# A change to a kernel

A Trainium2 kernel in raw Bass. Each change is traced through the code before it is run; then its result is given, and at the end why.

## The inputs

From the reference program:

~~~python
kernel_name = 'mk_gnn_preln_d1_gnn_r8_b0e3b5'
~~~

The reference program's inputs, by name, type and shape:

~~~text
x: float32 [12500, 128]
src: int32 [212500]
dst: int32 [212500]
edge_attr_64: float32 [212500, 64]
L0_gnn_u: float32 [64, 16]
L0_gnn_W1: float32 [193, 256]
L0_gnn_b1: float32 [256]
L0_gnn_g1: float32 [256]
L0_gnn_be1: float32 [256]
L0_gnn_W2: float32 [385, 385]
L0_gnn_b2: float32 [385]
L0_gnn_g2: float32 [385]
L0_gnn_be2: float32 [385]
L0_gnn_W3: float32 [385, 128]
L0_gnn_b3: float32 [128]
~~~

## The kernel

This version passes the check below. Parts that the changes do not touch are left out, as marked.

~~~python
from contextlib import ExitStack
import concourse.bass as bass
from concourse import mybir
F32, I32, U32, BF16 = mybir.dt.float32, mybir.dt.int32, mybir.dt.uint32, mybir.dt.bfloat16
ALU, ACT, AX = mybir.AluOpType, mybir.ActivationFunctionType, mybir.AxisListType
P = 128
EPS = 1e-5
WIN = 128
GT = 4
GE = GT * P
EA_GROUPS = 4
EA_SLOTS = 3
M_SLOTS = 7
Q_SLOTS = 3
M2_SLOTS = 6
SEL_SLOTS = 3
SG = 3
SPAN = 32
EB = SG * P
HALF = GE // 2
NODE_SLOTS = 3
X_GROUPS = 18
X_FIRST = 8
ROW_SLOTS = 4
SMALLEST = 1e-20
def ceil_div(a, b):
    return -(-a // b)
def build(nc, x, src_main, src_tail, dst_main, dst_tail, dst, ea_main, ea_tail, W1, b1, g1, be1, W2, b2, g2, be2, W3, b3, out):
    N, NF = x.shape
    EF, E = ea_tail.shape[0], dst.shape[0]
    L = W1.shape[1]
    D2 = W2.shape[0]
    assert NF == P and L == 2 * P and D2 == NF + L + 1
    KC = D2 // P
    GF = E // GE
    TAIL = E - GF * GE
    assert 0 < TAIL <= P and src_main.shape[1] == GF * GT and 2 * EF == P
    NG = GF + 1
    TCOLS = GF * GT + 1
    BN_ = 4 * P
    EW = max(TCOLS, 3 * BN_)
    NH = ceil_div(N, P)
    NPAD = max(N + WIN, NH * P, 12628)
    NB = ceil_div(N, BN_)
    XL = 2
    NXL = ceil_div(NB, XL)
    FULL_S = GF // SG
    NS = FULL_S + 1
    assert GF == SG * FULL_S + 1 and GT * SPAN == P
    GC = ceil_div(GT * NS, P)
    EAU = ceil_div(GF, EA_GROUPS)
    assert NH <= P and KC == 3 and NB >= 2
    RANGE, TURN, SEND, BACK = 1, 3, 5, 9
    def block_nodes(b):
        return min(BN_, N - b * BN_)
    def tiles_of(b):
        return [(t, b * BN_ + t * P, min(P, N - b * BN_ - t * P)) for t in range(ceil_div(block_nodes(b), P))]
    def halves(b):
        return ceil_div(len(tiles_of(b)), 2)
    def groups_of(s):
        return range(s * SG, min(NG, (s + 1) * SG))
    def tiles_of_set(s):
        return sum(tiles(g) for g in groups_of(s))
    def tiles(g):
        return GT if g < GF else 1
    def rows(g):
        return P if g < GF else TAIL
    SET_NODES = N * SG * GE
    def first_set(b):
        return max(0, b * BN_ * E // SET_NODES - 2)
    def last_set(b):
        return min(NS, ceil_div((b + 1) * BN_ * E, SET_NODES) + 1) if b < NB - 1 else NS
# ... lines 73 to 75 left out
    LAST = due[-1] + 10
    PRODUCT_STEP = (8, 9, 11, 12, 14, 15, 17, 18, 20)
    ROW_SET = (4, 7, 7)
# ... lines 79 to 91 left out
    P1_d = nc.dram_tensor("P1_d", (N, L), F32, kind="Internal").ap()
    m_d = nc.dram_tensor("m_d", (NG, P, GT * L), F32, kind="Internal").ap()
    range_d = nc.dram_tensor("range_d", (2 * GC, P), F32, kind="Internal").ap()
    with ExitStack() as ctx:
        def sb(name, shape, dt=F32):
            return ctx.enter_context(nc.sbuf_tensor(name, shape, dt))
        def sem(name):
            return ctx.enter_context(nc.semaphore(name))
        sums = sb("sums", [P, 2, NPAD])
        nodes = sb("nodes", [P, NH * P])
        late = sb("late", [P, 1024 * M2_SLOTS + 6 * L + SG * P])
        spare = sb("spare", [P, BN_])
        mid = sb("mid", [P, 5 * L])
# ... lines 105 to 108 left out
        def n1_rows(c, b):
            n, c0 = block_nodes(b), b * BN_
            if c:
                return plane[c][:, c0:c0 + n]
            return sums[:, 0, c0 - BN_:c0 - BN_ + n] if b else spare[:, 0:n]
        taken = [1024 * (M_SLOTS + Q_SLOTS + EA_SLOTS)]
        def early(cols, parts=P):
            a = taken[0]
            taken[0] += cols
            assert taken[0] <= 2 * NPAD
            return flat[0:parts, a:a + cols]
# ... lines 120 to 135 left out
        at = 3 * EW
# ... lines 137 to 151 left out
        at += P // 2
        assert at <= 1024 * M2_SLOTS + 6 * L and 3 * EW <= 1024 * M2_SLOTS
        late_end = at
        MEAN, EX2, VAR, SD, RS, A = range(6)
        C, INV, NEGT = EX2, VAR, SD
        at = 1024 * M2_SLOTS
        bn_row = late[:, at:at + 6 * L].rearrange("p (s f) -> p s f", f=L)
        m2_s = [late[:, 1024 * i:1024 * i + 1024] for i in range(M2_SLOTS)]
        sel = late[:, at:at + SEL_SLOTS * SG * P].rearrange("p (s t w) -> p s t w", s=SEL_SLOTS, w=SPAN)
        at += SEL_SLOTS * SG * P
# ... lines 162 to 167 left out
        fb_sel = late[:, 1024:1024 + GT * P].rearrange("p (k w) -> p k w", k=GT)
        assert 1024 + GT * P <= EW
        totals = mid[:, 0:2 * L]
        pick = mid[:, 2 * L:3 * L].rearrange("p (i q) -> p i q", i=2)
        g1_bc, be1_bc = mid[:, 3 * L:4 * L], mid[:, 4 * L:5 * L]
        slot_s = mid[:, 0:2 * L].rearrange("p (s f) -> p s f", s=2)
        scale_bc = mid[:, 3 * L:5 * L]
        x_n = [late[:, BN_ * i:BN_ * (i + 1)].rearrange("p (t f) -> p t f", t=4) for i in range(NODE_SLOTS)]
        o_n = [late[:, BN_ * (3 + i):BN_ * (4 + i)].rearrange("p (t f) -> p t f", t=4) for i in range(NODE_SLOTS)]
        ident = sb("ident", [P, P])
        iota = sb("iota", [P, P])
        ones = sb("ones", [P, P])
        eps = sb("eps", [P, 1])
        bcol = sb("bcol", [P, 1])
        W2s = sb("W2s", [P, 3, D2])
# ... lines 183 to 195 left out
        sgn = early(L)
# ... lines 197 to 215 left out
        wide_i = sb("wide_i", [1, 1], I32)
        a_col = sb("a_col", [P, 2])
        t_col = sb("t_col", [P, 2])
        cnt_s = sb("cnt_s", [NH, 2, P])
        bn2_st = sb("bn2_st", [P, KC, NB, 6])
        bn2_mv = sb("bn2_mv", [P, KC + 1, 2])
        bn2 = sb("bn2", [P, 4, KC + 1])
        fb_hi, fb_lo, fb_eq = sb("fb_hi", [P, GT]), sb("fb_lo", [P, GT]), sb("fb_eq", [P, GT])
        fb_w, fb_t = sb("fb_w", [P, 1]), sb("fb_t", [P, 1])
        psum = ctx.enter_context(nc.psum_tensor("psum", [P, 8, 512], F32))
        ps_m = [psum[:, 2 * i:2 * i + 2, :].rearrange("p a b -> p (a b)") for i in range(2)]
        ps_tot, ps_cnt, ps_col = psum[:, 4, :], psum[:, 5, :], psum[:, 6, :]
        ps_sum, ps_sq = psum[:, 0, :], psum[:, 2, :]
        ps_slot = [psum[:, i, 0:L] for i in range(2)]
        ps_seg = psum[:, 2, 0:2 * WIN]
        ps_bc = psum[:, 3, :]
        ps_odd, ps_bias = psum[:, 6, 0:P], psum[:, 6, 0:KC + 1]
        ps_n = [psum[:, 4 + i, :] for i in range(2)]
        ps_T = psum[:, 7, 0:L]
# ... lines 235 to 237 left out
        s_wp = sem("s_wp")
# ... lines 239 to 259 left out
        s_eam = sem("s_eam")
        s_m = sem("s_m")
        s_q = sem("s_q")
        s_hot = sem("s_hot")
        s_cnt = sem("s_cnt")
        s_st = sem("s_st")
        s_pick, s_tot, s_fin = sem("s_pick"), sem("s_tot"), sem("s_fin")
        s_eat = sem("s_eat")
        s_mw = [sem(f"s_mw{i}") for i in range(M_SLOTS)]
        s_var = sem("s_var")
        s_sd = sem("s_sd")
        s_row = sem("s_row")
        s_col = sem("s_col")
        s_cnts = sem("s_cnts")
        s_acol = sem("s_acol")
        s_tcol = sem("s_tcol")
        s_pad = sem("s_pad")
        s_w2 = sem("s_w2")
# ... lines 278 to 283 left out
        s_T = sem("s_T")
# ... lines 285 to 287 left out
        s_diff = sem("s_diff")
# ... lines 289 to 314 left out
        def row_tiles_dma(eng, dram, sbuf, b, to_sbuf, done):
            n = block_nodes(b)
            full = n // P
            parts = []
            if full:
                parts.append((dram[b * BN_:b * BN_ + full * P, :].rearrange("(t p) f -> p t f", p=P), sbuf[:, 0:full, :]))
            if n % P:
                parts.append((dram[b * BN_ + full * P:b * BN_ + n, :], sbuf[0:n % P, full, :]))
            for d, s in parts:
                eng.dma_start(s if to_sbuf else d, d if to_sbuf else s).then_inc(done, 16)
            return len(parts)
        def row_parts(b):
            n = block_nodes(b)
            return (1 if n // P else 0) + (1 if n % P else 0)
        def windows_free(eng):
            for s in range(M_SLOTS):
                eng.wait_ge(s_mw[s], 16 * len(range(s, NG, M_SLOTS)))
            eng.wait_ge(s_st, NG)
            eng.wait_ge(s_eam, NG)
        def full_and_rest(b):
            tl = tiles_of(b)
            full = sum(1 for q in tl if q[2] == P)
            return ([(0, full, P)] if full else []) + [(q[0], 1, q[2]) for q in tl if q[2] < P]
        def slot_count(b, per, slots=2):
            return 16 * sum(per(i) for i in range(b % slots, b + 1, slots))
        def table_written(eng):
            for b in range(max(0, NB - ROW_SLOTS), NB):
                eng.wait_ge(s_p1w[b % ROW_SLOTS], slot_count(b, row_parts, ROW_SLOTS))
        x_parts = [sum(row_parts(b) for b in range(c * XL, min(NB, c * XL + XL))) for c in range(NXL)]
        W1_LOADS, W_LOADS, COLUMN_LOADS = 6, 7, 8
        @block.sync
        def _(sp):
            for c in range(NXL):
# ... lines 348 to 351 left out
                                 (g1_bc[:, :], g1.partition_broadcast(P)), (W1a[:, :], W1[0:NF, :]),
                                 (W1c[0:EF, :], W1[NF + 1:, :]), (W1c[EF:, :], W1[NF + 1:, :])]:
                        sp.dma_start(d, s).then_inc(s_w1, 16)
            for d, s in [(be1_bc[:, :], be1.partition_broadcast(P)),
                         (W2s[:, 0, :], W2[0:NF, :]), (W2s[:, 1, :], W2[NF + 1:NF + 1 + P, :]),
                         (W2s[:, 2, :], W2[NF + 1 + P:, :]),
                         (W3s[:, :, :], W3[0:KC * P, :].rearrange("(c p) f -> p c f", p=P)),
                         (W3o_bc[:, :], W3[KC * P, :].partition_broadcast(P)), (b3_bc[:, :], b3.partition_broadcast(P))]:
# ... lines 360 to 374 left out
            def load_ea(u):
                if u >= EA_SLOTS:
                    sp.wait_ge(s_eam, EA_GROUPS * (u - EA_SLOTS + 1))
                a = u * EA_GROUPS * HALF
                n = min(EA_GROUPS * HALF, GF * HALF - a)
                sp.dma_start(ea_s[u % EA_SLOTS][:, 0:n], ea_main[:, a:a + n]).then_inc(s_ea[u % EA_SLOTS], 16)
# ... lines 381 to 389 left out
            for g in range(NG):
                u = g // EA_GROUPS + 1
                if g % EA_GROUPS == EA_GROUPS - 1 and u + EA_SLOTS - 1 < EAU:
                    load_ea(u + EA_SLOTS - 1)
                sp.wait_ge(s_m, g + 1)
                r, w = rows(g), tiles(g) * L
                sp.dma_start(m_d[g, 0:r, 0:w], m_s[g % M_SLOTS][0:r, 0:w]).then_inc(s_mw[g % M_SLOTS], 16)
# ... lines 397 to 430 left out
        def _(pool):
            pool.memset(idx[:, TCOLS - 1:], 0).then_inc(s_ei0, 1)
            pool.memset(dst_hi_i[:, TCOLS - 1:], 0).then_inc(s_ei0, 1)
            pool.memset(grp_i, 0).then_inc(s_ei0, 1)
            pool.memset(ident[:, :], 0.0).then_inc(s_const, 1)
            pool.iota(iota[:, :], pattern=[[1, P]], base=0, channel_multiplier=0,
                      allow_small_or_imprecise_dtypes=True).then_inc(s_const, 1)
            pool.iota(iota_b[:, :], pattern=[[1, P]], base=0, channel_multiplier=0,
                      allow_small_or_imprecise_dtypes=True).then_inc(s_const, 1)
            pool.memset(ones[:, :], 1.0).then_inc(s_const, 1)
            pool.memset(eps[:, :], EPS).then_inc(s_const, 1)
            pool.memset(bcol[:, :], 0.0).then_inc(s_const, 1)
            pool.wait_ge(s_const, 6)
# ... lines 444 to 453 left out
            for k in range(GT):
                if k:
                    pool.wait_ge(s_slotno, k)
                pool.iota(slot_no[k * SPAN:(k + 1) * SPAN, :], pattern=[[1, 1]], base=0, channel_multiplier=1,
                          allow_small_or_imprecise_dtypes=True).then_inc(s_slotno, 1)
            pool.wait_ge(s_slotno, GT)
            pool.memset(pick[:, :, :], 0.0).then_inc(s_pick, 1)
            pool.wait_ge(s_pick, 1)
            for i in range(4):
                pool.memset(pick[32 * i:32 * i + 1, i // 2, :], 1.0).then_inc(s_pick, 1)
            pool.wait_ge(s_ei, 48)
            table_written(pool)
            for g in range(NG):
# ... lines 467 to 477 left out
            def scale(b):
                n, c0 = block_nodes(b), b * BN_
                pool.wait_ge(s_scale, b + 1)
                v = sums[:, :, c0:c0 + n]
                pool.tensor_tensor(v, v, scale_bc[:, 0:n].unsqueeze(1).to_broadcast([P, 2, n]), ALU.mult).then_inc(s_n0, 1)
            pool.wait_ge(s_pick, 5)
            pool.wait_ge(s_T, 1)
            pool.wait_ge(s_col, 1)
            pool.wait_ge(s_flag, 1)
            flag = pool.alloc_register("wide_pool")
            pool.load(flag, wide_i[0:1, 0:1])
            with pool.If_eq(flag, 0):
                for s in range(LAST):
                    if s in scaled_at:
# ... lines 492 to 499 left out
                    pool.tensor_tensor(sel[:, s % SEL_SLOTS, 0:n, :],
                                       dst_f[:, s * SG * GT:s * SG * GT + n].unsqueeze(2).to_broadcast([P, n, SPAN]),
                                       iota[:, 0:SPAN].unsqueeze(1).to_broadcast([P, n, SPAN]), ALU.subtract).then_inc(s_diff, 1)
            with pool.Else():
                pool.wait_ge(s_B, 1)
# ... lines 505 to 512 left out
        def _(act):
            act.dma_start(idx[:, 0:TCOLS - 1], src_main).then_inc(s_idx, 16)
            with nc.allow_non_contiguous_dma(reason="a few hundred parameters, once"):
                for v, c in ((g2, g2c), (be2, be2c), (b2, b2c), (W2[NF, :], W2bc)):
                    act.dma_start(c[:, 0:KC], v[0:KC * P].rearrange("(c p) -> p c", p=P)).then_inc(s_wp, 16)
                    act.dma_start(c[:, KC:], v[KC * P:].partition_broadcast(P)).then_inc(s_wp, 16)
            act.wait_ge(s_const, 7)
            def chunk_tiles(c):
                return 4 * XL * c, min(4 * NB, 4 * XL * (c + 1))
            def ln_sqrt(c):
                a, z = chunk_tiles(c)
                act.wait_ge(s_lnmv, c + 1)
                act.activation(ln_r[:, a:z], ln_mv[:, a:z, 1], ACT.Sqrt, bias=eps[:, 0:1]).then_inc(s_lnsd, 1)
            def h_rows(b):
                if b >= ROW_SLOTS:
                    act.wait_ge(s_hT, b - ROW_SLOTS + 1)
                for t, a, r in tiles_of(b):
                    i = 4 * b + t
                    ins = act.activation(h_row[b % ROW_SLOTS][0:r, t, :], x_all[0:r, i, :], ACT.Relu,
                                         bias=ln_b[0:r, i:i + 1], scale=ln_r[0:r, i:i + 1])
                ins.then_inc(s_h, 1)
            def hT_copy(b):
                n = block_nodes(b)
                act.wait_ge(s_hT, b + 1)
                act.activation(hT[b][:, 0:n], psum[:, 6 + b % 2, 0:n], ACT.Copy).then_inc(s_hTs, 1)
            for c in range(min(2, NXL)):
                ln_sqrt(c)
# ... lines 540 to 549 left out
            for g in range(NG):
                r, w = rows(g), tiles(g) * L
                act.wait_ge(s_m, g + 1)
                if g >= Q_SLOTS:
                    act.wait_ge(s_st, g - Q_SLOTS + 1)
                act.activation(q_s[g % Q_SLOTS][0:r, 0:w], m_s[g % M_SLOTS][0:r, 0:w], ACT.Square).then_inc(s_q, 1)
                if g + 4 in xg_no:
                    j = xg_no[g + 4]
                    act.wait_ge(s_xmv, j + 1)
                    act.activation(xg_r[:, 4 * j:4 * j + 4], xg_mv[:, 4 * j:4 * j + 4, 1], ACT.Sqrt,
                                   bias=eps[:, 0:1]).then_inc(s_xsd, 1)
                if g + 3 in xg_no:
                    j = xg_no[g + 3]
# ... lines 563 to 567 left out
                if g + 2 in xg_no:
                    j = xg_no[g + 2]
                    act.wait_ge(s_xT, j + 1)
                    act.activation(xg[j][:, :, :], ps_m[(g + 2) % 2][:, 0:GE].rearrange("p (t e) -> p t e", t=GT),
                                   ACT.Copy).then_inc(s_xTs, 1)
            act.wait_ge(s_var, 1)
            act.activation(bn_row[:, SD, :], bn_row[:, VAR, :], ACT.Sqrt, bias=eps[:, 0:1]).then_inc(s_sd, 1)
            def init_block(b):
                n, c0 = block_nodes(b), b * BN_
                act.wait_ge(s_empty, b + 1)
                act.wait_ge(s_tcol, 1)
                for h in range(2):
                    ins = act.activation(sums[:, h, c0:c0 + n], ps_bc[:, 0:n], ACT.Copy, scale=t_col[:, h:h + 1])
                ins.then_inc(s_init, 1)
            def scale_rows(b):
                n = block_nodes(b)
                act.wait_ge(s_inv, sum(halves(i) for i in range(b + 1)))
                if b:
                    act.wait_ge(s_n0, b)
                act.activation(scale_bc[:, 0:n], ps_bc[:, 0:n], ACT.Copy).then_inc(s_scale, 1)
            def node_rows(b, c):
                n, c0 = block_nodes(b), b * BN_
                act.wait_ge(s_n1, KC * b + (KC if c else 1))
                if c:
                    act.wait_ge(s_oddacc, b + 1)
                act.wait_ge(s_b2, 1)
                act.activation(n1_rows(c, b), ps_n[(KC * b + c) % 2][:, 0:n], ACT.Identity, bias=b2c[:, c:c + 1]).then_inc(s_n1s, 1)
            windows_free(act)
            act.wait_ge(s_T, 1)
            act.wait_ge(s_col, 1)
            flag = act.alloc_register("wide_act")
            act.wait_ge(s_flag, 1)
            act.load(flag, wide_i[0:1, 0:1])
            with act.If_eq(flag, 0):
                def place_slots(s):
                    if s >= 2:
                        act.wait_ge(s_place, s - 1)
                    act.activation(dist[:, s % 2, :], iota[:, 0:WIN], ACT.Abs, bias=off_n[:, s:s + 1]).then_inc(s_dist, 1)
                    act.wait_ge(s_dist, s + 1)
                    if s >= 3:
                        act.wait_ge(s_seg, s - 2)
                    act.activation(place[:, s % 3, :], dist[:, s % 2, :], ACT.Relu,
                                   bias=ones[:, 0:1], scale=-1.0).then_inc(s_place, 1)
                def select_slots(s):
                    v = sel[:, s % SEL_SLOTS, 0:tiles_of_set(s), :]
                    act.wait_ge(s_diff, s + 1)
                    act.activation(v, v, ACT.Abs).then_inc(s_far, 1)
                    act.wait_ge(s_far, s + 1)
                    act.activation(v, v, ACT.Relu, bias=ones[:, 0:1], scale=-1.0).then_inc(s_sel, 1)
                select_slots(0)
                place_slots(0)
# ... lines 619 to 647 left out
            for b in range(NB):
# ... lines 649 to 653 left out
                if b == 0:
                    act.wait_ge(s_oddr, 1)
                    act.activation(odd[:, :], odd[:, :], ACT.Relu,
                                   bias=bn2[:, 3, KC:], scale=bn2[:, 2, KC:]).then_inc(s_oddr, 1)
        @block.vector
        def _(dve):
            steps = [0]
            def step(ins):
                steps[0] += 1
                ins.then_inc(s_v, 1)
                dve.wait_ge(s_v, steps[0])
            dve.wait_ge(s_const, 7)
            def ln_stats(c):
                lo, hi = c * XL, min(NB, c * XL + XL)
                dve.wait_ge(s_x[c], 16 * x_parts[c])
                tl = [(4 * b + t, r) for b in range(lo, hi) for t, _, r in tiles_of(b)]
                for i, r in tl:
                    ins = dve.bn_stats(ln_st[0:r, i, :], x_all[0:r, i, :])
                step(ins)
                for i, r in tl:
                    ins = dve.bn_aggr(ln_mv[0:r, i, :], ln_st[0:r, i, :])
                ins.then_inc(s_lnmv, 1)
            def ln_scale(c):
                a, z = 4 * XL * c, min(4 * NB, 4 * XL * (c + 1))
                dve.wait_ge(s_lnsd, c + 1)
                step(dve.reciprocal(ln_r[:, a:z], ln_r[:, a:z]))
                dve.scalar_tensor_tensor(ln_b[:, a:z], ln_mv[:, a:z, 0], -1.0, ln_r[:, a:z],
                                         ALU.mult, ALU.mult).then_inc(s_lnr, 1)
            dve.memset(ln_mv[:, :, :], 0.0)
            step(dve.memset(odd_col[:, :, :], 0.0))
            ln_stats(0)
            dve.wait_ge(s_w1, 16 * W1_LOADS)
            step(dve.tensor_scalar(sgn[:, :], g1_bc[:, :], 0.0, 2.0, ALU.is_ge, ALU.mult))
            step(dve.tensor_scalar(sgn[:, :], sgn[:, :], -1.0, None, ALU.add))
            dve.tensor_tensor(g1_bc[:, :], g1_bc[:, :], sgn[:, :], ALU.mult)
            step(dve.scalar_tensor_tensor(b1_bc[:, :], W1b_bc[:, :], bcol[:, 0:1], b1_bc[:, :], ALU.mult, ALU.add))
            dve.tensor_tensor(b1_bc[:, :], b1_bc[:, :], sgn[:, :], ALU.mult)
            dve.tensor_tensor(W1a[:, :], W1a[:, :], sgn[:, :], ALU.mult)
            dve.tensor_tensor(W1c[:, :], W1c[:, :], sgn[:, :], ALU.mult).then_inc(s_sgn, 1)
            def table_rows(b):
                dve.wait_ge(s_p1m, b + 1)
# ... lines 695 to 709 left out
            def split_destinations():
                dve.wait_ge(s_ei, 48)
                dve.tensor_copy(dst_f[:, :], dst_hi_i[:, :])
                step(dve.tensor_scalar(dst_lo_i[:, :], dst_hi_i[:, :], P - 1, None, ALU.bitwise_and))
                step(dve.tensor_scalar(dst_hi_i[:, :], dst_hi_i[:, :], P.bit_length() - 1, None,
                                       ALU.logical_shift_right))
                dve.tensor_copy(dst_hi, dst_hi_i[:, :])
                step(dve.tensor_copy(dst_lo, dst_lo_i[:, :]))
            def group_destinations():
                dve.wait_ge(s_grp, 16 * (ceil_div(GT * FULL_S, P) + GT))
                step(dve.tensor_copy(grp_f, grp_i))
            def group_range():
                step(dve.tensor_reduce(rng[:, 0:GC], grp_f, AX.X, ALU.min))
                dve.tensor_reduce(rng[:, GC:], grp_f, AX.X, ALU.max).then_inc(s_rng, 1)
            def node_bias():
                dve.wait_ge(s_w, 16 * W_LOADS)
                dve.wait_ge(s_wp, 16 * COLUMN_LOADS)
                dve.scalar_tensor_tensor(b2c[:, :], W2bc[:, :], bcol[:, 0:1], b2c[:, :], ALU.mult, ALU.add).then_inc(s_sgn, 1)
            ln_scale(0)
            for c in range(1, min(4, NXL)):
                ln_stats(c)
                if c == 1:
# ... lines 732 to 745 left out
            def turned_ranges():
                dve.wait_ge(s_rngT, 1)
                dve.tensor_copy(rngT[:, :], psum[0:2 * GC, 7, 0:P]).then_inc(s_rngs, 1)
            def windows_of_groups():
                dve.wait_ge(s_rngl, 32)
# ... lines 751 to 792 left out
            def one_hot(g):
                if g >= 2:
                    dve.wait_ge(s_cnt, g - 1)
                r = rows(g)
                for k in range(tiles(g)):
                    j = GT * g + k
                    dve.tensor_scalar(hot_hi[0:r, g % 2, k, 0:NH], iota_b[0:r, 0:NH], dst_hi[0:r, j:j + 1], None, ALU.is_equal)
                    ins = dve.tensor_scalar(hot_lo[0:r, g % 2, k, :], iota_b[0:r, :], dst_lo[0:r, j:j + 1], None, ALU.is_equal)
                ins.then_inc(s_hot, 1)
            def gathered_stats(j):
                dve.wait_ge(s_xg, 16 * GT * xg_n)
                for k in range(GT):
                    ins = dve.bn_stats(xg_st[:, k, :], xg[j][:, k, :])
                step(ins)
                for k in range(GT):
                    ins = dve.bn_aggr(xg_mv[:, 4 * j + k, :], xg_st[:, k, :])
                ins.then_inc(s_xmv, 1)
            def gathered_scale(j):
                r = xg_r[:, 4 * j:4 * j + 4]
                dve.wait_ge(s_xsd, j + 1)
                step(dve.reciprocal(r, r))
                dve.scalar_tensor_tensor(xg_b[:, 4 * j:4 * j + 4], xg_mv[:, 4 * j:4 * j + 4, 0], -1.0, r,
                                         ALU.mult, ALU.mult).then_inc(s_xr, 1)
            def gathered_before(g):
                return 16 * sum(tiles(i) for i in range(g % M_SLOTS, g + 1, M_SLOTS) if i not in xg_no)
            one_hot(0)
            for g in range(NG):
                s, r, w = g % M_SLOTS, rows(g), tiles(g) * L
                dve.wait_ge(s_eam, g + 1)
                if g in xg_no:
                    if g >= M_SLOTS:
                        dve.wait_ge(s_mw[s], 16 * (g // M_SLOTS))
                        dve.wait_ge(s_st, g - M_SLOTS + 1)
                    dve.tensor_tensor(m_s[s].rearrange("p (t f) -> p t f", f=L), ps_m[g % 2].rearrange("p (t f) -> p t f", f=L),
                                      b1_bc.unsqueeze(1).to_broadcast([P, GT, L]), ALU.add).then_inc(s_m, 1)
                else:
                    dve.wait_ge(s_gat[s], gathered_before(g))
                    dve.tensor_tensor(m_s[s][0:r, 0:w], ps_m[g % 2][0:r, 0:w], m_s[s][0:r, 0:w], ALU.add).then_inc(s_m, 1)
                if g + 1 < NG:
                    one_hot(g + 1)
# ... lines 833 to 836 left out
                if g + 3 in xg_no:
                    gathered_scale(xg_no[g + 3])
            dve.wait_ge(s_cnt, NG)
            step(dve.tensor_scalar(cnt_s[:, 1, :], ps_cnt[0:NH, 0:P], 1.0, None, ALU.max))
            dve.tensor_scalar(cnt_s[:, 0, :], ps_cnt[0:NH, 0:P], 0.5, None, ALU.is_lt)
            dve.reciprocal(cnt_s[:, 1, :], cnt_s[:, 1, :]).then_inc(s_cnts, 1)
            dve.wait_ge(s_st, NG)
            dve.tensor_copy(totals[:, :], ps_tot).then_inc(s_tot, 1)
            dve.wait_ge(s_fin, 1)
            for ps, row in ((ps_sum, MEAN), (ps_sq, EX2)):
                step(dve.tensor_scalar(bn_row[:, row, :], ps[:, 0:L], 1.0 / E, None, ALU.mult))
                step(dve.scalar_tensor_tensor(bn_row[:, row, :], ps[:, L:2 * L], 1.0 / E, bn_row[:, row, :],
                                              ALU.mult, ALU.add))
            step(dve.tensor_tensor(bn_row[:, VAR, :], bn_row[:, MEAN, :], bn_row[:, MEAN, :], ALU.mult))
            step(dve.tensor_tensor(bn_row[:, VAR, :], bn_row[:, EX2, :], bn_row[:, VAR, :], ALU.subtract))
            dve.tensor_scalar(bn_row[:, VAR, :], bn_row[:, VAR, :], 0.0, None, ALU.max).then_inc(s_var, 1)
            dve.wait_ge(s_sd, 1)
            step(dve.reciprocal(bn_row[:, RS, :], bn_row[:, SD, :]))
            step(dve.tensor_tensor(bn_row[:, A, :], g1_bc[:, :], bn_row[:, RS, :], ALU.mult))
            step(dve.tensor_tensor(bn_row[:, C, :], bn_row[:, A, :], bn_row[:, MEAN, :], ALU.mult))
            step(dve.tensor_tensor(bn_row[:, C, :], be1_bc[:, :], bn_row[:, C, :], ALU.subtract))
            step(dve.tensor_scalar(bn_row[:, A, :], bn_row[:, A, :], SMALLEST, None, ALU.max))
            step(dve.reciprocal(bn_row[:, INV, :], bn_row[:, A, :]))
            dve.tensor_tensor(bn_row[:, NEGT, :], bn_row[:, C, :], bn_row[:, INV, :], ALU.mult).then_inc(s_row, 1)
            dve.wait_ge(s_row, 1)
            dve.tensor_scalar(ps_T, bn_row[:, NEGT, :], -1.0, None, ALU.mult).then_inc(s_T, 1)
            dve.wait_ge(s_T, 1)
            flag = dve.alloc_register("wide_dve")
            dve.load(flag, wide_i[0:1, 0:1])
            def clip(slot, r, nt):
                v = slot[0:r, 0:nt * L].rearrange("p (k f) -> p k f", f=L)
                return dve.tensor_tensor(v, v, ps_T[0:r, :].unsqueeze(1).to_broadcast([r, nt, L]), ALU.max)
            def columns():
                dve.wait_ge(s_col, 1)
                cols = ps_col.rearrange("p (v f) -> p v f", f=P)[:, :, 0]
                dve.tensor_copy(a_col[:, :], cols[:, 0:2]).then_inc(s_acol, 1)
                dve.wait_ge(s_acol, 1)
                dve.tensor_scalar(t_col[:, :], cols[:, 2:4], -1.0, None, ALU.mult).then_inc(s_tcol, 1)
                for h in range(2):
                    ins = dve.tensor_scalar(W2s[:, 1 + h, :], W2s[:, 1 + h, :], a_col[:, h:h + 1], None, ALU.mult)
                ins.then_inc(s_w2, 1)
                dve.wait_ge(s_w2, 1)
                dve.tensor_copy(odd_col[:, :, SPAN - 1:SPAN], W2s[:, :, KC * P:]).then_inc(s_oddw, 1)
            def shift_bias():
                windows_free(dve)
                dve.memset(sums[:, :, N:max(N + WIN, NH * P)], 0.0).then_inc(s_pad, 1)
                dve.wait_ge(s_pad, 1)
                dve.wait_ge(s_biasm, 1)
                dve.tensor_tensor(b2c[:, :], b2c[:, :], ps_bias, ALU.subtract).then_inc(s_b2, 1)
            def statistics(b, c):
                n, c0 = block_nodes(b), b * BN_
                dve.wait_ge(s_n1s, KC * b + c + 1)
                dve.bn_stats(bn2_st[:, c, b, :], n1_rows(c, b)).then_inc(s_bst, 1)
            with dve.If_eq(flag, 0):
                def add_window(s):
                    at = dve.value_load(base_i[0:1, s:s + 1], min_val=0, max_val=N - 1)
                    dve.wait_ge(s_init, 1 + max(b for b in range(NB) if first_set(b) <= s))
                    dve.wait_ge(s_seg, s + 1)
                    if s:
                        dve.wait_ge(s_add, s)
                    win = sums[:, :, bass.ds(at, WIN)]
                    dve.tensor_tensor(win, win, ps_seg.rearrange("p (h w) -> p h w", h=2), ALU.add).then_inc(s_add, 1)
                for g in range(SG * LAST):
                    if g < NG:
# ... lines 901 to 994 left out
        def _(pe):
            pe.wait_ge(s_const, 7)
            pe.wait_ge(s_sgn, 1)
            def turn(b):
                pe.wait_ge(s_h, b + 1)
                if b >= 2:
                    pe.wait_ge(s_hTs, b - 1)
                for t, _, r in tiles_of(b):
                    ins = pe.transpose(psum[:, 6 + b % 2, t * P:t * P + r], h_row[b % ROW_SLOTS][0:r, t, :], ident[0:r, 0:r])
                ins.then_inc(s_hT, 1)
            def table(b):
                pe.wait_ge(s_hTs, b + 1)
                if b >= 2:
                    pe.wait_ge(s_p1, b - 1)
                for t, _, r in tiles_of(b):
                    ins = pe.matmul(ps_m[b % 2][0:r, t * L:(t + 1) * L], hT[b][:, t * P:t * P + r], W1a[:, :],
                                    start=True, stop=True)
                ins.then_inc(s_p1m, 1)
# ... lines 1013 to 1033 left out
            for g in range(NG):
                u, r = g // EA_GROUPS, rows(g)
                if g >= 2:
                    pe.wait_ge(s_m, g - 1)
                if g < GF:
                    if g % EA_GROUPS == 0:
# ... lines 1040 to 1051 left out
                else:
                    pe.wait_ge(s_eat, 16)
                    ins = pe.matmul(ps_m[g % 2][0:r, 0:L], ea_t[:, :], W1c[0:EF, :], start=True, stop=True)
                ins.then_inc(s_eam, 1)
                pe.wait_ge(s_hot, g + 1)
                for k in range(tiles(g)):
                    ins = pe.matmul(ps_cnt[0:NH, 0:P], hot_hi[0:r, g % 2, k, 0:NH], hot_lo[0:r, g % 2, k, :],
                                    start=(g == 0 and k == 0), stop=(g == NG - 1), skip_group_check=True)
                ins.then_inc(s_cnt, 1)
                if g >= 1:
                    stats(g - 1)
                if g + 1 in xg_no:
                    j, buf = xg_no[g + 1], ps_m[(g + 1) % 2]
                    pe.wait_ge(s_xh, j + 1)
                    pe.wait_ge(s_m, g + 2 - 2)
                    for k in range(GT):
                        ins = pe.transpose(buf[:, k * P:(k + 1) * P], xg[j][:, k, :], ident[:, :])
                    ins.then_inc(s_xT, 1)
                if g == TURN:
                    pe.wait_ge(s_rng, 1)
                    pe.transpose(psum[0:2 * GC, 7, 0:P], rng[:, :], ident[:, :]).then_inc(s_rngT, 1)
            stats(NG - 1)
            pe.wait_ge(s_tot, 1)
            pe.wait_ge(s_pick, 5)
            pe.wait_ge(s_m, NG)
            pe.matmul(ps_sum, pick[:, 0, :], totals[:, :], start=True, stop=True)
            pe.matmul(ps_sq, pick[:, 1, :], totals[:, :], start=True, stop=True).then_inc(s_fin, 1)
            pe.wait_ge(s_row, 1)
            for i, (v, h) in enumerate(((A, 0), (A, 1), (NEGT, 0), (NEGT, 1))):
                ins = pe.transpose(ps_col[:, i * P:(i + 1) * P], bn_row[:, v, h * P:(h + 1) * P], ident[:, :])
            ins.then_inc(s_col, 1)
            def window(nt, r, slot, sel_k, width, bank_ap, done):
                for k in range(nt):
                    for h in range(2):
                        ins = pe.matmul(bank_ap[:, h * width:(h + 1) * width],
                                        slot[0:r, k * L + h * P:k * L + (h + 1) * P], sel_k(k)[0:r, :],
                                        start=(k == 0 and h == 0), stop=(k == nt - 1), skip_group_check=True)
                ins.then_inc(done, 1)
            def node_bias():
                pe.wait_ge(s_w2, 1)
                for c in range(KC + 1):
                    for h in range(2):
                        w = W2s[:, 1 + h, c * P:(c + 1) * P] if c < KC else W2s[:, 1 + h, KC * P:].to_broadcast([P, P])
                        ins = pe.matmul(ps_bias[:, c:c + 1], w, t_col[:, h:h + 1], start=(h == 0), stop=(h == 1))
                ins.then_inc(s_biasm, 1)
            def spread(row, b, t0, nt):
                for t, _, r in tiles_of(b)[t0:t0 + nt]:
                    ins = pe.matmul(ps_bc[:, t * P:t * P + r], ident[0:NH, 4 * b + t:4 * b + t + 1].to_broadcast([NH, P]),
                                    row[:, 0:r], start=True, stop=True)
                return ins
            def empty_nodes(b, scaled):
                pe.wait_ge(s_cnts, 1)
                if b:
                    pe.wait_ge(s_init, b)
                if scaled:
                    pe.wait_ge(s_scale, scaled)
                spread(cnt_s[:, 0, :], b, 0, 4).then_inc(s_empty, 1)
            def inverse_counts(b, h, started):
                pe.wait_ge(s_init, started)
                if b:
                    pe.wait_ge(s_scale, b)
                spread(cnt_s[:, 1, :], b, 2 * h, 2).then_inc(s_inv, 1)
            def odd_rows(b, k):
                pe.wait_ge(s_oddw, 1)
                pe.wait_ge(s_b2, 1)
                if k:
                    pe.wait_ge(s_n0, b + 1)
                v = (nodes, plane[0], plane[1])[k]
                for t, a, r in tiles_of(b):
                    ins = pe.matmul(ps_odd[t * SPAN:(t + 1) * SPAN, 0:r], odd_col[:, k, SPAN - 1 - b:2 * SPAN - 1 - b],
                                    v[:, a:a + r], start=(b == 0 and k == 0), stop=(b == NB - 1 and k == KC - 1),
                                    skip_group_check=True)
                if k == KC - 1:
                    ins.then_inc(s_oddacc, 1)
            def product(b, u):
                n, c0, c, k = block_nodes(b), b * BN_, u // KC, u % KC
                unit = KC * b + c
                if k == 0 and unit >= 2:
                    pe.wait_ge(s_n1s, unit - 1)
                if u == 1:
                    pe.wait_ge(s_n0, b + 1)
                v = (nodes, plane[0], plane[1])[k]
                ins = pe.matmul(ps_n[unit % 2][:, 0:n], W2s[:, k, c * P:(c + 1) * P], v[:, c0:c0 + n], start=(k == 0), stop=(k == 2))
                if k == 2:
                    ins.then_inc(s_n1, 1)
# ... lines 1137 to 1155 left out
                def node_sums(s):
                    pe.wait_ge(s_slot, s + 1)
                    pe.wait_ge(s_place, s + 1)
                    if s:
                        pe.wait_ge(s_add, s)
                    for h in range(2):
                        ins = pe.matmul(ps_seg[:, h * WIN:(h + 1) * WIN], slot_s[:, s % 2, h * P:(h + 1) * P],
                                        place[:, s % 3, :], start=True, stop=True)
                    ins.then_inc(s_seg, 1)
# ... lines 1165 to 1212 left out
def kernel(x, src, dst, edge_attr_64, L0_gnn_u, L0_gnn_W1, L0_gnn_b1, L0_gnn_g1, L0_gnn_be1, L0_gnn_W2,
# ... lines 1214 to 1219 left out
    def spread(v):
        whole = full // (SG * GE) * (SG * GE)
        w = v[:whole].reshape((-1, GT, SG, P) + v.shape[1:]).swapaxes(1, 2).reshape((whole,) + v.shape[1:])
        return np.concatenate([w, v[whole:full]])
    def columns(v):
        return np.ascontiguousarray(spread(v).reshape(-1, P).T), np.ascontiguousarray(v[full:].reshape(-1, 1))
# ... lines 1226 to 1239 left out
    aps = {k: nc.dram_tensor(f"in_{k}", v.shape, mybir.dt.from_np(v.dtype), kind="ExternalInput").ap()
           for k, v in arrays.items()}
    o = nc.dram_tensor("out", arrays["x"].shape, F32, kind="ExternalOutput").ap()
# ... lines 1243 to 1246 left out
~~~

## The check

Each version is built for the chip and then run in the instruction-level simulator with its race detector on. The run must end, and the outputs must be finite and agree with the reference within bounds. A version can fail by a data race, a semaphore race, a deadlock, NaN or inf, wrong values, a read of memory that it has not written, or a refusal by the build. The simulator fills memory that was never written with NaN and refuses most reads of bytes that still belong to an earlier tile.

## Change 1, to the kernel above

~~~diff
--- before.py
+++ after.py
@@ -152,10 +152,7 @@
         at += P // 2
         assert at <= 1024 * M2_SLOTS + 6 * L and 3 * EW <= 1024 * M2_SLOTS
         late_end = at
-        MEAN, EX2, VAR, SD, RS, A = range(6)
-        C, INV, NEGT = EX2, VAR, SD
         at = 1024 * M2_SLOTS
-        bn_row = late[:, at:at + 6 * L].rearrange("p (s f) -> p s f", f=L)
         m2_s = [late[:, 1024 * i:1024 * i + 1024] for i in range(M2_SLOTS)]
         sel = late[:, at:at + SEL_SLOTS * SG * P].rearrange("p (s t w) -> p s t w", s=SEL_SLOTS, w=SPAN)
         at += SEL_SLOTS * SG * P
@@ -168,8 +165,8 @@
         fb_sel = late[:, 1024:1024 + GT * P].rearrange("p (k w) -> p k w", k=GT)
         assert 1024 + GT * P <= EW
         totals = mid[:, 0:2 * L]
-        pick = mid[:, 2 * L:3 * L].rearrange("p (i q) -> p i q", i=2)
-        g1_bc, be1_bc = mid[:, 3 * L:4 * L], mid[:, 4 * L:5 * L]
+        diag = mid[:, 2 * L:3 * L].rearrange("p (h f) -> p h f", h=2)
+        g1_bc = mid[:, 3 * L:4 * L]
         slot_s = mid[:, 0:2 * L].rearrange("p (s f) -> p s f", s=2)
         scale_bc = mid[:, 3 * L:5 * L]
         x_n = [late[:, BN_ * i:BN_ * (i + 1)].rearrange("p (t f) -> p t f", t=4) for i in range(NODE_SLOTS)]
@@ -216,6 +213,10 @@
         wide_i = sb("wide_i", [1, 1], I32)
         a_col = sb("a_col", [P, 2])
         t_col = sb("t_col", [P, 2])
+        pick = sb("pick", [P, 2])
+        g1_col, be1_col = sb("g1_col", [P, 2]), sb("be1_col", [P, 2])
+        bn_col = sb("bn_col", [P, 6, 2])
+        MEAN, VAR, SD, RS, C, INV = range(6)
         cnt_s = sb("cnt_s", [NH, 2, P])
         bn2_st = sb("bn2_st", [P, KC, NB, 6])
         bn2_mv = sb("bn2_mv", [P, KC + 1, 2])
@@ -224,8 +225,8 @@
         fb_w, fb_t = sb("fb_w", [P, 1]), sb("fb_t", [P, 1])
         psum = ctx.enter_context(nc.psum_tensor("psum", [P, 8, 512], F32))
         ps_m = [psum[:, 2 * i:2 * i + 2, :].rearrange("p a b -> p (a b)") for i in range(2)]
-        ps_tot, ps_cnt, ps_col = psum[:, 4, :], psum[:, 5, :], psum[:, 6, :]
-        ps_sum, ps_sq = psum[:, 0, :], psum[:, 2, :]
+        ps_tot, ps_cnt = psum[:, 4, :], psum[:, 5, :]
+        ps_fin = psum[:, 0, 0:4].rearrange("p (h v) -> p h v", h=2)
         ps_slot = [psum[:, i, 0:L] for i in range(2)]
         ps_seg = psum[:, 2, 0:2 * WIN]
         ps_bc = psum[:, 3, :]
@@ -268,10 +269,9 @@
         s_mw = [sem(f"s_mw{i}") for i in range(M_SLOTS)]
         s_var = sem("s_var")
         s_sd = sem("s_sd")
-        s_row = sem("s_row")
-        s_col = sem("s_col")
+        s_abs = sem("s_abs")
+        s_diag = sem("s_diag")
         s_cnts = sem("s_cnts")
-        s_acol = sem("s_acol")
         s_tcol = sem("s_tcol")
         s_pad = sem("s_pad")
         s_w2 = sem("s_w2")
@@ -341,7 +341,7 @@
             for b in range(max(0, NB - ROW_SLOTS), NB):
                 eng.wait_ge(s_p1w[b % ROW_SLOTS], slot_count(b, row_parts, ROW_SLOTS))
         x_parts = [sum(row_parts(b) for b in range(c * XL, min(NB, c * XL + XL))) for c in range(NXL)]
-        W1_LOADS, W_LOADS, COLUMN_LOADS = 6, 7, 8
+        W1_LOADS, W_LOADS, COLUMN_LOADS = 6, 6, 10
         @block.sync
         def _(sp):
             for c in range(NXL):
@@ -352,8 +352,7 @@
                                  (g1_bc[:, :], g1.partition_broadcast(P)), (W1a[:, :], W1[0:NF, :]),
                                  (W1c[0:EF, :], W1[NF + 1:, :]), (W1c[EF:, :], W1[NF + 1:, :])]:
                         sp.dma_start(d, s).then_inc(s_w1, 16)
-            for d, s in [(be1_bc[:, :], be1.partition_broadcast(P)),
-                         (W2s[:, 0, :], W2[0:NF, :]), (W2s[:, 1, :], W2[NF + 1:NF + 1 + P, :]),
+            for d, s in [(W2s[:, 0, :], W2[0:NF, :]), (W2s[:, 1, :], W2[NF + 1:NF + 1 + P, :]),
                          (W2s[:, 2, :], W2[NF + 1 + P:, :]),
                          (W3s[:, :, :], W3[0:KC * P, :].rearrange("(c p) f -> p c f", p=P)),
                          (W3o_bc[:, :], W3[KC * P, :].partition_broadcast(P)), (b3_bc[:, :], b3.partition_broadcast(P))]:
@@ -457,10 +456,10 @@
                 pool.iota(slot_no[k * SPAN:(k + 1) * SPAN, :], pattern=[[1, 1]], base=0, channel_multiplier=1,
                           allow_small_or_imprecise_dtypes=True).then_inc(s_slotno, 1)
             pool.wait_ge(s_slotno, GT)
-            pool.memset(pick[:, :, :], 0.0).then_inc(s_pick, 1)
+            pool.memset(pick[:, :], 0.0).then_inc(s_pick, 1)
             pool.wait_ge(s_pick, 1)
             for i in range(4):
-                pool.memset(pick[32 * i:32 * i + 1, i // 2, :], 1.0).then_inc(s_pick, 1)
+                pool.memset(pick[32 * i:32 * i + 1, i // 2:i // 2 + 1], 1.0 / E).then_inc(s_pick, 1)
             pool.wait_ge(s_ei, 48)
             table_written(pool)
             for g in range(NG):
@@ -480,11 +479,12 @@
                 pool.wait_ge(s_scale, b + 1)
                 v = sums[:, :, c0:c0 + n]
                 pool.tensor_tensor(v, v, scale_bc[:, 0:n].unsqueeze(1).to_broadcast([P, 2, n]), ALU.mult).then_inc(s_n0, 1)
-            pool.wait_ge(s_pick, 5)
-            pool.wait_ge(s_T, 1)
-            pool.wait_ge(s_col, 1)
             pool.wait_ge(s_flag, 1)
             flag = pool.alloc_register("wide_pool")
+            pool.wait_ge(s_pick, 5)
+            pool.wait_ge(s_m, NG)
+            pool.wait_ge(s_cnt, NG)
+            pool.wait_ge(s_eam, NG)
             pool.load(flag, wide_i[0:1, 0:1])
             with pool.If_eq(flag, 0):
                 for s in range(LAST):
@@ -516,6 +516,8 @@
                 for v, c in ((g2, g2c), (be2, be2c), (b2, b2c), (W2[NF, :], W2bc)):
                     act.dma_start(c[:, 0:KC], v[0:KC * P].rearrange("(c p) -> p c", p=P)).then_inc(s_wp, 16)
                     act.dma_start(c[:, KC:], v[KC * P:].partition_broadcast(P)).then_inc(s_wp, 16)
+                for v, c in ((g1, g1_col), (be1, be1_col)):
+                    act.dma_start(c[:, :], v.rearrange("(h p) -> p h", p=P)).then_inc(s_wp, 16)
             act.wait_ge(s_const, 7)
             def chunk_tiles(c):
                 return 4 * XL * c, min(4 * NB, 4 * XL * (c + 1))
@@ -571,7 +573,7 @@
                     act.activation(xg[j][:, :, :], ps_m[(g + 2) % 2][:, 0:GE].rearrange("p (t e) -> p t e", t=GT),
                                    ACT.Copy).then_inc(s_xTs, 1)
             act.wait_ge(s_var, 1)
-            act.activation(bn_row[:, SD, :], bn_row[:, VAR, :], ACT.Sqrt, bias=eps[:, 0:1]).then_inc(s_sd, 1)
+            act.activation(bn_col[:, SD, :], bn_col[:, VAR, :], ACT.Sqrt, bias=eps[:, 0:1]).then_inc(s_sd, 1)
             def init_block(b):
                 n, c0 = block_nodes(b), b * BN_
                 act.wait_ge(s_empty, b + 1)
@@ -593,8 +595,7 @@
                 act.wait_ge(s_b2, 1)
                 act.activation(n1_rows(c, b), ps_n[(KC * b + c) % 2][:, 0:n], ACT.Identity, bias=b2c[:, c:c + 1]).then_inc(s_n1s, 1)
             windows_free(act)
-            act.wait_ge(s_T, 1)
-            act.wait_ge(s_col, 1)
+            act.wait_ge(s_cnt, NG)
             flag = act.alloc_register("wide_act")
             act.wait_ge(s_flag, 1)
             act.load(flag, wide_i[0:1, 0:1])
@@ -685,7 +686,6 @@
             dve.wait_ge(s_w1, 16 * W1_LOADS)
             step(dve.tensor_scalar(sgn[:, :], g1_bc[:, :], 0.0, 2.0, ALU.is_ge, ALU.mult))
             step(dve.tensor_scalar(sgn[:, :], sgn[:, :], -1.0, None, ALU.add))
-            dve.tensor_tensor(g1_bc[:, :], g1_bc[:, :], sgn[:, :], ALU.mult)
             step(dve.scalar_tensor_tensor(b1_bc[:, :], W1b_bc[:, :], bcol[:, 0:1], b1_bc[:, :], ALU.mult, ALU.add))
             dve.tensor_tensor(b1_bc[:, :], b1_bc[:, :], sgn[:, :], ALU.mult)
             dve.tensor_tensor(W1a[:, :], W1a[:, :], sgn[:, :], ALU.mult)
@@ -725,6 +725,7 @@
                 dve.wait_ge(s_w, 16 * W_LOADS)
                 dve.wait_ge(s_wp, 16 * COLUMN_LOADS)
                 dve.scalar_tensor_tensor(b2c[:, :], W2bc[:, :], bcol[:, 0:1], b2c[:, :], ALU.mult, ALU.add).then_inc(s_sgn, 1)
+                dve.scalar_tensor_tensor(g1_col[:, :], g1_col[:, :], -1.0, g1_col[:, :], ALU.mult, ALU.max).then_inc(s_abs, 1)
             ln_scale(0)
             for c in range(1, min(4, NXL)):
                 ln_stats(c)
@@ -843,23 +844,23 @@
             dve.wait_ge(s_st, NG)
             dve.tensor_copy(totals[:, :], ps_tot).then_inc(s_tot, 1)
             dve.wait_ge(s_fin, 1)
-            for ps, row in ((ps_sum, MEAN), (ps_sq, EX2)):
-                step(dve.tensor_scalar(bn_row[:, row, :], ps[:, 0:L], 1.0 / E, None, ALU.mult))
-                step(dve.scalar_tensor_tensor(bn_row[:, row, :], ps[:, L:2 * L], 1.0 / E, bn_row[:, row, :],
-                                              ALU.mult, ALU.add))
-            step(dve.tensor_tensor(bn_row[:, VAR, :], bn_row[:, MEAN, :], bn_row[:, MEAN, :], ALU.mult))
-            step(dve.tensor_tensor(bn_row[:, VAR, :], bn_row[:, EX2, :], bn_row[:, VAR, :], ALU.subtract))
-            dve.tensor_scalar(bn_row[:, VAR, :], bn_row[:, VAR, :], 0.0, None, ALU.max).then_inc(s_var, 1)
+            dve.wait_ge(s_abs, 1)
+            mean, var, sd, rs, c, inv = (bn_col[:, i, :] for i in (MEAN, VAR, SD, RS, C, INV))
+            step(dve.tensor_copy(mean, ps_fin[:, :, 0]))
+            step(dve.tensor_tensor(var, mean, mean, ALU.mult))
+            step(dve.tensor_tensor(var, ps_fin[:, :, 1], var, ALU.subtract))
+            dve.tensor_scalar(var, var, 0.0, None, ALU.max).then_inc(s_var, 1)
             dve.wait_ge(s_sd, 1)
-            step(dve.reciprocal(bn_row[:, RS, :], bn_row[:, SD, :]))
-            step(dve.tensor_tensor(bn_row[:, A, :], g1_bc[:, :], bn_row[:, RS, :], ALU.mult))
-            step(dve.tensor_tensor(bn_row[:, C, :], bn_row[:, A, :], bn_row[:, MEAN, :], ALU.mult))
-            step(dve.tensor_tensor(bn_row[:, C, :], be1_bc[:, :], bn_row[:, C, :], ALU.subtract))
-            step(dve.tensor_scalar(bn_row[:, A, :], bn_row[:, A, :], SMALLEST, None, ALU.max))
-            step(dve.reciprocal(bn_row[:, INV, :], bn_row[:, A, :]))
-            dve.tensor_tensor(bn_row[:, NEGT, :], bn_row[:, C, :], bn_row[:, INV, :], ALU.mult).then_inc(s_row, 1)
-            dve.wait_ge(s_row, 1)
-            dve.tensor_scalar(ps_T, bn_row[:, NEGT, :], -1.0, None, ALU.mult).then_inc(s_T, 1)
+            step(dve.reciprocal(rs, sd))
+            step(dve.tensor_tensor(a_col[:, :], g1_col[:, :], rs, ALU.mult))
+            step(dve.tensor_tensor(c, a_col[:, :], mean, ALU.mult))
+            step(dve.tensor_tensor(c, be1_col[:, :], c, ALU.subtract))
+            step(dve.tensor_scalar(a_col[:, :], a_col[:, :], SMALLEST, None, ALU.max))
+            step(dve.reciprocal(inv, a_col[:, :]))
+            dve.scalar_tensor_tensor(t_col[:, :], c, -1.0, inv, ALU.mult, ALU.mult).then_inc(s_tcol, 1)
+            dve.wait_ge(s_tcol, 1)
+            for h in range(2):
+                dve.tensor_scalar(diag[:, h, :], ident[:, :], t_col[:, h:h + 1], None, ALU.mult).then_inc(s_diag, 1)
             dve.wait_ge(s_T, 1)
             flag = dve.alloc_register("wide_dve")
             dve.load(flag, wide_i[0:1, 0:1])
@@ -867,11 +868,6 @@
                 v = slot[0:r, 0:nt * L].rearrange("p (k f) -> p k f", f=L)
                 return dve.tensor_tensor(v, v, ps_T[0:r, :].unsqueeze(1).to_broadcast([r, nt, L]), ALU.max)
             def columns():
-                dve.wait_ge(s_col, 1)
-                cols = ps_col.rearrange("p (v f) -> p v f", f=P)[:, :, 0]
-                dve.tensor_copy(a_col[:, :], cols[:, 0:2]).then_inc(s_acol, 1)
-                dve.wait_ge(s_acol, 1)
-                dve.tensor_scalar(t_col[:, :], cols[:, 2:4], -1.0, None, ALU.mult).then_inc(s_tcol, 1)
                 for h in range(2):
                     ins = dve.tensor_scalar(W2s[:, 1 + h, :], W2s[:, 1 + h, :], a_col[:, h:h + 1], None, ALU.mult)
                 ins.then_inc(s_w2, 1)
@@ -1074,12 +1070,15 @@
             pe.wait_ge(s_tot, 1)
             pe.wait_ge(s_pick, 5)
             pe.wait_ge(s_m, NG)
-            pe.matmul(ps_sum, pick[:, 0, :], totals[:, :], start=True, stop=True)
-            pe.matmul(ps_sq, pick[:, 1, :], totals[:, :], start=True, stop=True).then_inc(s_fin, 1)
-            pe.wait_ge(s_row, 1)
-            for i, (v, h) in enumerate(((A, 0), (A, 1), (NEGT, 0), (NEGT, 1))):
-                ins = pe.transpose(ps_col[:, i * P:(i + 1) * P], bn_row[:, v, h * P:(h + 1) * P], ident[:, :])
-            ins.then_inc(s_col, 1)
+            for h in range(2):
+                for i in range(2):
+                    ins = pe.matmul(ps_fin[:, h, :], totals[:, i * L + h * P:i * L + (h + 1) * P], pick[:, :],
+                                    start=(i == 0), stop=(i == 1))
+            ins.then_inc(s_fin, 1)
+            for h in range(2):
+                pe.wait_ge(s_diag, h + 1)
+                ins = pe.matmul(ps_T[:, h * P:(h + 1) * P], ones[:, :], diag[:, h, :], start=True, stop=True)
+            ins.then_inc(s_T, 1)
             def window(nt, r, slot, sel_k, width, bank_ap, done):
                 for k in range(nt):
                     for h in range(2):
~~~

### Trace

1. Hunks in order.
- Layout: `bn_row` and its row indices leave `late`. `pick` leaves `mid[2L:3L]`, which becomes `diag`. `be1_bc` goes.
- New tensors: `pick [P,2]`, `g1_col`, `be1_col`, `bn_col [P,6,2]`.
- PSUM: `ps_col` (bank 6), `ps_sum` (bank 0) and `ps_sq` (bank 2) go; `ps_fin` takes four columns of bank 0.
- Semaphores: `s_row`, `s_col`, `s_acol` go; `s_abs`, `s_diag` come.
- Loads: `W_LOADS` 7 to 6, `COLUMN_LOADS` 8 to 10; one sync load goes, two ACT loads come.
- Pool: `pick` memsets hold `1.0 / E`; the waits on `s_T`, `s_col` become `s_m`, `s_cnt`, `s_eam` at NG.
- ACT: Sqrt works on `bn_col`; the waits on `s_T`, `s_col` become `s_cnt`.
- DVE: absolute value of `g1_col`, column arithmetic, `diag`, a shorter `columns()`.
- PE: `ps_fin` matmuls, then `ps_T` matmuls.

2. Load counts. The sync list keeps W2s three times, W3s, W3o_bc and b3_bc: 6, matching `W_LOADS`. ACT issues 4*2 = 8 loads plus 2, so `s_wp` ends at 160 = 16*10. `node_bias` in DVE waits for the full 160 before it reads `g1_col`, so no partial count is trusted. The new loads sit inside the non-contiguous permission; L = 2P makes `"(h p) -> p h"` a [128,2] view. `W1_LOADS` still counts `g1_bc`, which `sgn` still reads. The counts agree.

3. Is the sign treatment kept? Formerly `g1_bc` was multiplied by its sign. Now `(g1*-1) max g1` is |g1|, written in place and signalled on `s_abs`; DVE waits `s_abs` 1 before using it. `be1_col` is covered by the same earlier `s_wp` wait on DVE. Same value, ordered.

4. Sums. `pick` column 0 has 1/E at partitions 0 and 32, column 1 at 64 and 96 (i//2 = 0,0,1,1). The first memset is waited on with `s_pick` 1, and PE waits for 5. For h=0, i=0 PE contracts `totals[:, 0:128]` with `pick`; for i=1, `totals[:, 256:384]`. For h=1 the columns are 128:256 and 384:512. The old code added `ps[:, 0:L]` and `ps[:, L:2L]`, the same pairing. Output partition p, half h, column 0 is the mean and column 1 is E[x²]. Which partitions of `ps_tot` the stats write is in `stats`, left out; the old product also contracted all 128 partitions of `totals`, so exposure to unwritten rows is the same operand read.

5. Does the second `start=True` in bank 0 spoil the first group? The Trainium skill's PSUM page says a first matmul clears written bits over the whole bank, not data. The order is h0 start, h0 accumulate, h1 start, h1 accumulate. The h=0 group is complete when h=1 clears, and its data stays. Matmuls complete in program order, so `s_fin` on the last covers all four. Earlier DVE reads of bank 0 as `ps_m[0]` are closed by `pe.wait_ge(s_m, NG)`.

6. DVE column chain. `mean` is copied from `ps_fin[:, :, 0]`, stride 2, two elements. `mean` is squared into `var`, then `ps_fin[:, :, 1] - var` has one PSUM input, which is legal. Each intermediate goes through `step`, which waits. `var` is clamped and signalled on `s_var`; ACT writes SD and signals `s_sd`; DVE waits. RS, A, C, the clamp and INV follow with `step`. Finally `t_col = c * -1 * inv`, where the old code had NEGT = C*INV and then times -1. Equal. The local name `c` shadows a loop variable already local there; `statistics(b, c)` has its own parameter.

7. Threshold broadcast. `diag[:, h, :] = ident * t_col[:, h]`, after `s_tcol` 1. PE waits `s_diag` 1, then 2; DVE is strict FIFO, so count 1 means h=0. `ones.T @ diag` puts t[n] on every partition, the remaining terms being 0 times a finite number (A is at least 1e-20). The output is 128 columns at bank 7 offset h*128; the second start clears bits only, and nothing accumulates. DVE waits `s_T` 1 before `clip` reads.

8. Does bank 7 have another live user? PE's transpose of `rng` was read by DVE (into `rngT`) before `s_diag` in its stream, and the ACT `hT` copies precede the tables. PE's write comes after `s_diag`, so after those. `diag` occupies `mid[2L:3L]`, disjoint from `totals`/`slot_s` (0:2L) and `scale_bc` (3L:5L).

9. Deadlock question around `s_T`: DVE waits `s_T` after both `diag` writes, and PE needs only `s_diag`. PE waits `s_tot`, given by DVE before `s_fin`. No cycle.

10. The removed waits are the sharpest place. `sel` starts at float 6144 of `late`, inside the old `bn_row`, and early buffers may reach 7680. Pool now starts `sel` without `s_T`. `bn_row` no longer exists, so its reason is gone. The remaining early contents are not all printed; what their users finish by can be checked: W1c reads by PE end at `s_eam` NG; one-hot operands, written by DVE and read by PE, end at `s_cnt` NG; `b1_bc` and gathered tiles end at `s_m` NG. Pool waits all three.

11. ACT writes `dist` and `place`. It waited `s_m` up to NG in its loop, `windows_free` gives `s_st`, `s_eam` and `s_mw`, and `s_cnt` NG is added. Does `off_n` still arrive? Its writer appears to be `windows_of_groups`, left out; ACT waits `s_flag` and, through `s_m` NG, the last group of the DVE loop. The call site is not printed. Nothing printed puts that writer after the loop.

12. `init_block` writes `sums` only after `s_empty`, which PE gives after `s_T`, and after `s_tcol` 1, still incremented once. `columns()` reads `a_col` after its `step` on the same queue; PE's `node_bias` reads `t_col` behind `s_w2`. `scale_bc` overwrites `g1_bc` only after PE's later `s_inv`, long after the `sgn` reads. Every old user of `s_col` printed is gone.

13. Space grows by 8+8+8+48 = 72 bytes per partition before padding; the total cannot be formed.

14. Weighing. Arithmetic, counts, banks and handshakes all agree. The riskiest new access is Pool's earlier write of `sel` over early buffers of `late`, closed by `pool.wait_ge(s_cnt, NG)` with `s_m` and `s_eam`. The residual risk is an unprinted early tenant or the `off_n` order. The forecast is that the version passes.

Verdict before the run: it passes the check (chance of passing: 83 in 100).

### Result

The version passed the check. It also gave the right result on a Trainium2 chip.

## Why change 1 passed

A near version failed with a data race:

~~~text
RaceCondition: Serialization hazard (Pool instruction with Q7 core 0 writing SBUF partitions 32-47 then Pool instruction with Q7 core 2 writing SBUF partitions 32-47): the earlier instruction is Pool instruction #86 and engine Pool is only synchronized with Pool instructions through #84 when the current instruction issues; two Q7 cores both reading, or both writing, the same 16 SBUF partitions at the same time can corrupt data and hang the Pool engine (seen on trn2 hardware). Make the Pool engine wait for the earlier instruction's completion before it issues the current one.
Earlier instruction:
[cut]
~~~

From that version to this one:

~~~diff
--- before.py
+++ after.py
@@ -482,4 +482,5 @@
             pool.wait_ge(s_flag, 1)
             flag = pool.alloc_register("wide_pool")
+            pool.wait_ge(s_pick, 5)
             pool.wait_ge(s_m, NG)
             pool.wait_ge(s_cnt, NG)
~~~

The change drops Pool's `pool.wait_ge(s_T, 1)` and `pool.wait_ge(s_col, 1)`. In the old code DVE signalled `s_T` and PE signalled `s_col`, and both came after `s_fin`, which PE could signal only after its own `pe.wait_ge(s_pick, 5)`. The new waits at NG on `s_m`, `s_cnt` and `s_eam` do not imply that the `pick` memsets are complete, since PE waits for 5 only after its group loop.

The easiest break is therefore Pool against itself. The memsets on `pick[32 * i:32 * i + 1, ...]` start at partitions 0, 32, 64 and 96, and the Q7 cores count from the start partition. The one at 32 is core 0's, on partitions 32-47. A later Pool instruction starting at 0, likely the `sel` `tensor_tensor`, gives those partitions to core 2.

The message's rule is that two cores must not both write the same 16 partitions unless Pool waits for the earlier one. `pool.wait_ge(s_pick, 5)`, kept and moved next to the new waits, supplies this.

The near version lacks only that line. Its message names #86 (core 0, partitions 32-47) against core 2, with Pool synchronized through #84. That fits `pool.wait_ge(s_pick, 1)` covering the first memset and nothing covering the four after it; likely #86 is the one with `i` = 1. The GPSIMD page agrees that consecutive Pool instructions are no barrier between cores.

The trace in hindsight. Step 10's "gathered tiles end at `s_m` NG" cannot mean the `m_s` slots, which ACT's Square and the store to `m_d` read after `s_m`. The recounts hold: 160 for `s_wp`, 72 bytes, 6144 and 7680.

The arithmetic and handshakes of steps 2 to 9 are sound, but the real Pool risk was missed. Step 1 lists the replaced Pool waits without saying that `pool.wait_ge(s_pick, 5)` stays, moved. Step 4 credits that count only to PE. Steps 10 and 14 close Pool's `sel` write with `s_m`, `s_cnt` and `s_eam`, which do not order it after the `pick` memsets.

Step 10 rested on unprinted tenants of `late`, step 11 on the unprinted `off_n` writer, and steps 4 and 8 on `stats` and unprinted call sites. The pass settles these for the checked run, and the chip gave the right result. The near version on a chip: not run.

To carry over. When a change replaces the waits before a full-height Pool instruction, check that some remaining wait covers each earlier Pool instruction that started at another partition, because the same partitions then belong to different Q7 cores.
